# A change to a kernel

A Trainium2 kernel in raw Bass. Each change is traced through the code before it is run; then its result is given, and at the end why.

## The inputs

From the reference program:

~~~python
kernel_name = 'mk_lm_tower_d1_tok_ids1024_r4_47531c'
~~~

The reference program's inputs, by name, type and shape:

~~~text
x: int32 [32, 128]
L0_tok_weight: float32 [50257, 256]
L0_attn_q_proj: float32 [256, 256]
L0_attn_k_proj: float32 [256, 256]
L0_attn_v_proj: float32 [256, 256]
L0_attn_o_proj: float32 [256, 256]
L0_ffn_wg: float32 [256, 8]
L0_ffn_W1: float32 [8, 256, 1024]
L0_ffn_b1: float32 [8, 1024]
L0_ffn_W2: float32 [8, 1024, 256]
L0_ffn_b2: float32 [8, 256]
~~~

## The kernel

This version passes the check below. Parts that the changes do not touch are left out, as marked.

~~~python
from contextlib import ExitStack
import concourse.bass as bass
from concourse import mybir
P = 128
F32 = mybir.dt.float32
F32R = mybir.dt.float32r
BF16 = mybir.dt.bfloat16
U32 = mybir.dt.uint32
I32 = mybir.dt.int32
ALU = mybir.AluOpType
# ... lines 11 to 17 stand in the diff
ROW = 260
class Turn:
    def __init__(self, n, off, period):
        self.n, self.off, self.period = n, off, period
        self.slot = off % period
    def times(self, per, more=0):
        base = per * self.off + more
        return base if isinstance(self.n, int) else self.n * (per * self.period) + base
    def round(self, per, more=0):
        base = per * (self.off // self.period) + more
        return base if isinstance(self.n, int) else self.n * per + base
    def back(self, k):
        return Turn(self.n, self.off - k, self.period)
def wait(engine, semaphore, value):
    if isinstance(value, int) and value <= 0:
        return
    engine.wait_ge(semaphore, value)
def hold(engine, semaphore, value):
    wait(engine, semaphore, value)
    if not isinstance(value, int):
        engine.nop(nofuse=True)
def lm_block(nc, x, table, wq, wk, wv, wo, wg, W1, b1, W2, b2, out):
    NB, S = x.shape
    D = table.shape[1]
    E, _, F = W1.shape
    H, DK = 16, D // 16
    N = NB * S
    CAP = int(N / E * 1.25) + 1
    KC = D // P
    GB = 2
    NG = NB // GB
    GT = GB * S
    QUADS = H // 4
    PARTS = 3
    KS_ROWS = 6 * DK
    SCALE = float(DK) ** -0.5
    NT = 6
    TS = -(-CAP // NT)
    TS += TS % 2
    SL = NT * TS
    NH = SL // 2
    FC = F // P
    NOWHERE = 1 << 20
    assert S == P and TS <= P and NH <= 512
    slots = nc.dram_tensor("rows_of_slots", [E * SL, ROW], F32)
    qparts = [nc.dram_tensor(f"q_parts{i}", [PARTS, D, GT], BF16) for i in range(RING)]
    kparts = [nc.dram_tensor(f"k_parts{i}", [PARTS, D, GT], BF16) for i in range(RING)]
    outf = out.rearrange("b s d -> (b s) d")
    with ExitStack() as whole:
        def sb_in(scope):
            return lambda name, shape, dt: scope.enter_context(nc.sbuf_tensor(name, shape, dt))
        sb = sb_in(whole)
        def sem(name):
            return whole.enter_context(nc.semaphore(name))
        bank = {n: whole.enter_context(nc.psum_tensor(n, [P, 512], F32))
                for n in ("S0", "S1", "C0", "C1", "PV", "M0", "M1", "M2")}
        bS = [bank["S0"], bank["S1"]]
# ... lines 75 to 81 stand in the diff
        d_raw = [sem(f"d_raw{q}") for q in range(2)]
        d_rows, d_slot, v_pos = sem("d_rows"), [sem(f"d_slot{i}") for i in range(2)], sem("v_pos")
        def load_w1(eng, e, q):
            eng.dma_start(raw[q][:, 0:KC * F].rearrange("p (k f) -> p k f", k=KC),
                          W1[bass.ds(e, 1)].rearrange("a (k p) f -> p (a k) f", p=P)).then_inc(d_raw[q], 16)
        def load_w2(eng, e, q):
            eng.dma_start(raw[q][:, KC * F:].rearrange("p (c d) -> p c d", c=FC),
                          W2[bass.ds(e, 1)].rearrange("a (c p) d -> p (a c) d", p=P)).then_inc(d_raw[q], 16)
        load_half = (load_w1, load_w2)
        routing = attention_phase(nc, sb_in, sem, locals())
        experts = expert_phase(nc, sb_in, sem, locals())
        block = whole.enter_context(nc.Block())
        @block.sync
        def _(sp):
            routing["sync"](sp)
            experts["sync"](sp)
# ... lines 98 to 113 left out
def attention_phase(nc, sb_in, sem, v):
    x, table, wq, wk, wv, wo, wg, b1, b2 = (v[n] for n in ("x", "table", "wq", "wk", "wv", "wo", "wg", "b1", "b2"))
    NB, S, D, E, H, DK, CAP, KC, GB, NG, GT, QUADS = (
        v[n] for n in ("NB", "S", "D", "E", "H", "DK", "CAP", "KC", "GB", "NG", "GT", "QUADS"))
    PARTS, KS_ROWS, SCALE, SL, FC, NOWHERE, N = (
        v[n] for n in ("PARTS", "KS_ROWS", "SCALE", "SL", "FC", "NOWHERE", "N"))
    slots, qparts, kparts, outf = (v[n] for n in ("slots", "qparts", "kparts", "outf"))
    bS, bC, bPV, bM0, bM1, bM2 = (v[n] for n in ("bS", "bC", "bPV", "bM0", "bM1", "bM2"))
    identf, biases, halfneg, raw, load_half = (
        v[n] for n in ("identf", "biases", "halfneg", "raw", "load_half"))
    BIG = float(NOWHERE)
    BLANKS = 6
    SPREAD = E * SL // 96 // BLANKS
    Q_PAIRS = ((0, 0), (1, 2), (0, 1))
    K_PAIRS = ((1, 2), (0, 0), (0, 1))
    with ExitStack() as scope:
# ... lines 130 to 138 stand in the diff
        limit = sb("limit", [P, E], F32)
        blank = raw[0][0:96, 0:SPREAD * ROW]
        wraw = raw[1][:, 0:4 * KC * D].rearrange("p (m c d) -> p m c d", m=4, c=KC)
        wh = [sb(f"wh{m}", [P, KC, D], F32R) for m in range(4)]
# ... lines 143 to 145 left out
        xi = sb("xi", [NB, S], I32)
        xf = sb("xf", [NB, S], F32)
# ... lines 148 to 151 left out
        rs1 = sb("rs1", [P, GB], F32)
        xn = sb("xn", [P, GB, D], F32)
        xth = sb("xth", [P, KC, GT], F32R)
        xtl = sb("xtl", [P, KC, GT], F32R)
        qp = sb("qp", [P, PARTS, KC, GT], BF16)
# ... lines 157 to 164 stand in the diff
        pt = [sb(f"pt{i}", [P, 4, S], F32) for i in range(4)]
        osb = [sb(f"os{i}", [P, QUADS, S], F32) for i in range(GB)]
        rec = sb("rec", [P, GB, H], F32)
        on = sb("on", [P, GB, D], F32)
        oth = sb("oth", [P, KC, GT], F32R)
        otl = sb("otl", [P, KC, GT], F32R)
# ... lines 171 to 174 left out
        x2t = sb("x2t", [P, KC, GT], F32)
# ... lines 176 to 179 left out
        dl = sb("dl", [P, GB, E], F32)
        ex = sb("ex", [P, GB, E], F32)
        se = sb("se", [P, GB], F32)
        cn = sb("cn", [P, GB, E], F32)
# ... lines 184 to 190 stand in the diff
        d_k = [sem(f"d_k{i}") for i in range(RING)]
# ... lines 192 to 197 stand in the diff
            sem("pe_" + n) for n in ("T", "Q", "K", "V", "S", "mT", "C", "PV", "OT", "oT", "O", "x2T", "lg", "rk"))
        a_xth, a_q1, a_q2, a_k1, a_k2, a_V, a_exp, a_nm, a_os, a_oth, a_x2t, a_ex = (
            sem("a_" + n) for n in ("xth", "q1", "q2", "k1", "k2", "V", "exp", "nm", "os", "oth", "x2t", "ex"))
        v_st1, v_mv1, v_ve1, v_xn, v_xtl, v_qr, v_kr, v_mx, v_rec, v_on, v_otl = (
            sem("v_" + n) for n in ("st1", "mv1", "ve1", "xn", "xtl", "qr", "kr", "mx", "rec", "on", "otl"))
        v_h1, v_st2, v_mv2, v_ve2, v_xn2, v_lmax, v_leq, v_first, v_dl, v_se, v_w = (
            sem("v_" + n) for n in ("h1", "st2", "mv2", "ve2", "xn2", "lmax", "leq", "first", "dl", "se", "w"))
        v_oh, v_cn, v_over, v_pl, v_pm, v_base = (
            sem("v_" + n) for n in ("oh", "cn", "over", "pl", "pm", "base"))
        p_q3, p_k3, p_sel, p_rs1, p_rs2 = (sem("p_" + n) for n in ("q3", "k3", "sel", "rs1", "rs2"))
        def group(n, off):
            if isinstance(n, int) and not 0 <= off < NG:
                return None
            return Turn(n, off, RING)
        LAST = NG + AHEAD
        def steps(eng, step):
            for i in range(LAST):
                step(0, i)
        def final(g):
            return g.off == NG - 1
# ... lines 218 to 221 left out
        def shift_unit(n, i, s, lag):
            d, u = divmod(s - lag, UNITS)
            return group(n, i + d), u
        S_LAG, C_LAG, PV_LAG = UNITS + 4, 2 * UNITS + 7, 3 * UNITS + 1
        def weight_columns(w, m):
            bank = (bM1, bM2, bS[0], bS[1])[m]
            if m > 1:
                return [(w[:, :, :], bank[:, :].rearrange("p (k d) -> p k d", k=KC))]
            return [(w[:, k, c * P:(c + 1) * P].rearrange("p (d j) -> p d j", d=DK),
                     bank[:, k * D:(k + 1) * D].rearrange("p (j c d) -> p c d j", c=KC, d=DK)[:, c])
                    for k in range(KC) for c in range(KC)]
        def sync(sp):
            sp.dma_start(xi[:, :], x).then_inc(d_x, 16)
            for m, w in enumerate((wq, wk, wv, wo)):
                sp.dma_start(wraw[:, m], w.rearrange("(c p) d -> p c d", p=P)).then_inc(d_w, 16)
# ... lines 237 to 245 stand in the diff
                    if first == second:
                        rows_of = rows_of.to_broadcast([DK, 2, H * GT])
                    sp.dma_start(stacked[r:KS_ROWS:3, :, :], rows_of).then_inc(done, 16)
            def step(n, i):
# ... lines 250 to 255 stand in the diff
                    hold(sp, p_k3, g.times(1, 1))
                    sp.dma_start(kparts[g.slot][:, :, :].rearrange("a (p k) t -> p a (k t)", p=P),
                                 kp[:, :, :, :].rearrange("p a k t -> p a (k t)")).then_inc(d_kw, 16)
                if g:
                    hold(sp, d_qw, g.times(16, 16))
                    stacks(qparts[g.slot], qs[g.slot], Q_PAIRS, d_q[g.slot])
                    hold(sp, d_kw, g.times(16, 16))
                    stacks(kparts[g.slot], ks[g.slot], K_PAIRS, d_k[g.slot])
                if i == 1:
                    sp.wait_ge(v_blank, 2)
                for c in range(BLANKS):
                    if i == min(c + 1, BLANKS - 1):
                        sp.dma_start(slots[:, :].rearrange("(p a m) c -> p a (m c)", p=96, a=BLANKS)[:, c], blank
                                     ).then_inc(d_init, 16)
                if i == BLANKS + 1:
                    sp.wait_ge(d_init, 16 * BLANKS)
                if BLANKS < i <= BLANKS + 4:
                    e, half = divmod(i - BLANKS - 1, 2)
                    load_half[half](sp, e, e)
                g = group(n, i - 6)
                if g:
                    hold(sp, v_h1, g.times(1, 1))
                    sp.dma_start(outf[bass.ds(g.times(GT), GT), :].rearrange("(b p) c -> p b c", p=P),
                                 h[:, bass.ds(g.times(GB), GB), 0:D]).then_inc(d_rows, 16)
# ... lines 280 to 292 stand in the diff
            pool.iota(h[:, :, D + 3].bitcast(U32), pattern=[[P, NB]], base=0, channel_multiplier=1).then_inc(g_set, 1)
            def store_slots(g, b):
                if g.off == 0:
                    pool.wait_ge(d_init, 16 * BLANKS)
                hold(pool, v_xn2, g.times(1, 1))
                hold(pool, v_w, g.times(1, 1))
                hold(pool, v_pos, g.times(1, 1))
                pool.indirect_dma_start(out=slots[:, :],
                                        out_offset=bass.IndirectOffsetOnAxis(ap=pos[g.slot % 2][:, b:b + 1], axis=0),
                                        in_=h[:, GB * g.off + b, :], in_offset=None,
                                        bounds_check=E * SL - 1, oob_is_err=False).then_inc(d_slot[g.slot % 2], 16)
            def gather(g):
                wait(pool, d_g[g % RING], 16 * GB * (g // RING))
                for b in range(GB * g, GB * g + GB):
# ... lines 307 to 318 stand in the diff
                gather(g)
            del gathers[:1]
            def step(n, i):
                for s in range(UNITS):
                    g, u = shift_unit(n, i, s, C_LAG)
                    if g:
                        buf = pt[u % 4]
                        hold(pool, a_exp, g.times(UNITS, u + 1))
                        pool.affine_select(out=buf[:, :, :], in_=buf[:, :, :], compare_op=ALU.is_ge, fill=0.0,
                                           base=0, pattern=[[0, 4], [1, S]], channel_multiplier=-1
                                           ).then_inc(p_sel, 1)
                    g = group(n, i)
                    if g and s == 2:
                        wait(pool, a_q2, g.times(1, 1))
                        pool.tensor_tensor(qp[:, 2], qr[:, :, :], qp[:, 1], ALU.subtract).then_inc(p_q3, 1)
                    if g and s == 3:
                        wait(pool, a_k2, g.times(1, 1))
                        pool.tensor_tensor(kp[:, 2], kr[:, :, :], kp[:, 1], ALU.subtract).then_inc(p_k3, 1)
                    g = group(n, i + 1)
                    if g and s == (0 if i < 2 else 5):
                        wait(pool, v_ve1, g.times(1, 1))
                        pool.tensor_tensor(rs1[:, :], ve1[:, :], halfneg[:, 0:GB], ALU.pow).then_inc(p_rs1, 1)
                    g = group(n, i - 4)
                    if g and s == 7:
                        wait(pool, v_ve2, g.times(1, 1))
                        pool.tensor_tensor(mv2[:, :, 1], ve2[:, :], halfneg[:, 0:GB], ALU.pow).then_inc(p_rs2, 1)
# ... lines 345 to 349 left out
            steps(pool, step)
        def scalar(act):
            for m in range(4):
                act.wait_ge(pe_w, m + 1)
# ... lines 354 to 359 stand in the diff
                    if g:
                        wait(act, pe_C, g.times(UNITS, u + 1))
                        wait(act, pe_PV, g.times(UNITS, u - 3))
                        act.activation(pt[u % 4][:, :, :], bC[u % 2][:, :].rearrange("p (j t) -> p j t", j=4),
                                       ACT.Exp, scale=SCALE).then_inc(a_exp, 1)
                def values(g, b):
                    if g:
                        wait(act, pe_PV, g.times(UNITS, 4 * b + 4))
                        act.activation(osb[b][:, :, :], bPV[:, :].rearrange("p (a t) -> p a t", a=QUADS),
                                       ACT.Copy).then_inc(a_os, 1)
                def first_part(g, done, src, parts, w_done, first_done):
                    wait(act, done, g.times(1, 1))
                    wait(act, w_done, g.times(16))
                    act.activation(parts[:, 0], src[:, :].rearrange("p (k t) -> p k t", k=KC), ACT.Copy
                                   ).then_inc(first_done, 1)
                def second_part(g, rest_done, parts, rest, second_done):
                    wait(act, rest_done, g.times(1, 1))
                    act.activation(parts[:, 1], rest[:, :, :], ACT.Copy).then_inc(second_done, 1)
                def from_bank(dst, src, done, g, signal):
                    wait(act, done, g.times(1, 1))
                    act.activation(dst[:, :, :], src[:, :].rearrange("p (k t) -> p k t", k=KC), ACT.Copy
                                   ).then_inc(signal, 1)
                g0, g2, g3, g4, g5, g6 = (group(n, i - k) for k in (0, 2, 3, 4, 5, 6))
# ... lines 383 to 395 left out
                if g0:
                    first_part(g0, pe_K, bM2, kp, d_kw, a_k1)
                scores(3)
                if g4:
# ... lines 400 to 405 stand in the diff
                    act.activation(nm[g2.slot][:, :], bM2[0:GB * H, 0:S], ACT.Copy, scale=-1.0).then_inc(a_nm, 1)
                    hold(act, a_nm, g2.times(1, 1))
                    hold(act, pe_C, g2.back(RING - 1).times(UNITS))
                    act.dma_start(qs[g2.slot][KS_ROWS:KS_ROWS + 1, :, :].rearrange("p h (b t) -> p (h b) t", b=GB),
                                  nm[g2.slot][:, :]).then_inc(d_sh[g2.slot], 16)
                values(g3, 0)
                scores(5)
                if g5:
                    if final(g5):
                        wait(act, pe_lg, g5.times(1))
                    from_bank(x2t, turn_bank(g5), pe_x2T, g5, a_x2t)
                scores(6)
                scores(7)
                if g0:
                    wait(act, pe_V, g0.times(1, 1))
                    wait(act, pe_PV, g0.back(RING - 1).times(UNITS))
                    act.activation(va[g0.slot][:, :, :, 0:DK].rearrange("p b h d -> p (b h) d"),
                                   bM1[:, :].rearrange("p (c d) -> p c d", d=DK), ACT.Copy).then_inc(a_V, 1)
            steps(act, step)
        def tensor(pe):
            def turn4(dst, src):
                for k in range(KC):
                    for b in range(GB):
                        at = (k * GB + b) * P
                        last = pe.transpose(dst[:, at:at + P], src[:, b, k * P:(k + 1) * P], identf[:, :])
# ... lines 431 to 443 stand in the diff
                dst = [bM1, bM2, bS[0], bS[1]][m]
                for k in range(KC):
                    for c in range(KC):
                        last = pe.transpose(dst[:, k * D + c * P:k * D + (c + 1) * P],
                                            wraw[:, m, c, k * P:(k + 1) * P], identf[:, :])
                last.then_inc(pe_w, 1)
            pe.wait_ge(d_c, 48)
            pe.transpose(bC[0][:, 0:E * (FC + KC)], bias_raw[:, :], identf[0:E * (FC + KC), 0:E * (FC + KC)]
                         ).then_inc(pe_bias, 1)
            pe.wait_ge(v_idt, 1)
            pe.wait_ge(v_xn, 1)
            turn4(bM0, xn).then_inc(pe_T, 1)
            idle_work(bPV, 7)
            pe.wait_ge(a_wh, 4)
# ... lines 458 to 467 stand in the diff
                    k = m // 3
                    last = pe.matmul(dst, lhs[a](k), rhs[b](k), start=(m == 0), stop=(m == len(pairs) - 1))
                return last
            def project(dst, m):
                for c in range(KC):
                    last = passes(dst[:, c * GT:(c + 1) * GT],
# ... lines 474 to 476 left out
            def turn_values(dst, g, b):
                wait(pe, a_os, g.times(GB, b + 1))
                for a in range(QUADS):
                    last = pe.transpose(dst[:, a * P:(a + 1) * P], osb[b][:, a, :], identf[:, :])
                last.then_inc(pe_OT, 1)
            def step(n, i):
                for s in range(UNITS):
                    idle_work(bPV if i < NG else bS[0], FILL.get((i, s), 0))
                    g, u = shift_unit(n, i, s, S_LAG)
                    if g:
# ... lines 487 to 501 stand in the diff
                        if u == 0:
                            wait(pe, d_sh[g.slot], g.round(16, 16))
                        b = u // QUADS
                        wait(pe, a_exp, g.times(UNITS, u - 1))
# ... lines 506 to 513 stand in the diff
                        wait(pe, v_h1, g.times(1))
                        wait(pe, a_V, g.times(1, 4) if group(n, i - 1) else NG)
                        turn_values(bM1, g, 1)
                    if g and s == 3:
                        wait(pe, v_on, g.times(GB, GB))
# ... lines 519 to 524 left out
                    if g and s == 7:
                        wait(pe, v_h1, g.back(4).times(1, 1))
                        wait(pe, a_V, g.times(1))
                        for b in range(GB):
                            last = passes(bM1[:, b * D:(b + 1) * D],
                                          [lambda k, t=t, b=b: t[:, k, b * S:(b + 1) * S] for t in (xth, xtl)],
# ... lines 531 to 533 left out
                    if g and s == 7:
                        if g.off == 1:
                            idle_work(bPV, 3)
# ... lines 537 to 541 left out
                    if g and s == 4:
                        wait(pe, v_mx, g.times(UNITS, UNITS))
# ... lines 544 to 546 left out
                        pe.transpose(bM2[0:GB * H, 0:S], mx[g.slot][:, :, :].rearrange("p h b -> p (h b)"), identf[:, :]).then_inc(pe_mT, 1)
                    g = group(n, i - 4)
                    if g and s == 5:
                        wait(pe, a_oth, g.times(1, 1))
                        wait(pe, v_otl, g.times(1, 1))
                        for b in range(GB):
                            last = passes(bM1[:, b * D:(b + 1) * D],
                                          [lambda k, t=t, b=b: t[:, k, b * S:(b + 1) * S] for t in (oth, otl)],
# ... lines 555 to 562 left out
                    if g and s == 6:
                        wait(pe, a_x2t, g.times(1, 1))
                        for b in range(GB):
                            for k in range(KC):
                                last = pe.matmul(logit_bank(g)[:, b * E:(b + 1) * E], x2t[:, k, b * S:(b + 1) * S],
# ... lines 568 to 570 left out
                    if g and s == 7 and final(g):
                        wait(pe, v_xn2, g.times(1, 1))
                        wait(pe, a_exp, UNITS * NG)
                        turn4(turn_bank(g), xn2).then_inc(pe_x2T, 1)
                    g = group(n, i - 6)
                    if g and s == 1:
                        wait(pe, v_oh, g.times(1, 1))
                        wait(pe, v_dl, g.times(1, 1))
                        pe.matmul(bM2[:, 0:E], trib[:, :], oh[:, 0, :], start=True, stop=True)
                        pe.matmul(bM2[:, E:2 * E], trib[:, :], oh[:, 1, :], start=True, stop=False)
                        pe.matmul(bM2[:, E:2 * E], onesb[:, :], oh[:, 0, :], start=False, stop=True)
                        pe.matmul(bM2[:, 2 * E:3 * E], onesb[:, :], oh[:, 0, :], start=True, stop=False)
                        pe.matmul(bM2[:, 2 * E:3 * E], onesb[:, :], oh[:, 1, :], start=False, stop=True
# ... lines 584 to 595 left out
                    g, u = shift_unit(n, i, s, PV_LAG)
                    if g:
                        b = u // QUADS
                        if u == 0:
                            wait(pe, a_V, g.times(1, 1))
                        if u % QUADS == 0:
                            wait(pe, a_os, g.times(GB, b))
                        wait(pe, p_sel, g.times(UNITS, u + 1))
                        for j in range(4):
                            hh = (u % QUADS) * 4 + j
                            last = pe.matmul(bPV[32 * j:32 * j + 32, (u % QUADS) * S:(u % QUADS + 1) * S],
                                             va[g.slot][:, b, hh, :], pt[u % 4][:, j, :], start=True, stop=True)
                        last.then_inc(pe_PV, 1)
            steps(pe, step)
            idle_work(bS[0], 44)
        def vector(dve):
            dve.wait_ge(d_x, 16)
# ... lines 613 to 626 stand in the diff
            dve.tensor_scalar(limit[:, :], eps_of[:, 0:E], float(SL), float(CAP - 1), ALU.mult, ALU.add
                              ).then_inc(v_cst, 1)
            dve.memset(blank, 0.0).then_inc(v_blank, 1)
            dve.wait_ge(v_blank, 1)
            dve.memset(blank.rearrange("p (m c) -> p m c", c=ROW)[:, :, D + 3].bitcast(U32), NOWHERE).then_inc(v_blank, 1)
            def low_weights(m):
                dve.wait_ge(a_wh, m + 1)
                for (dst, src), (high, _) in zip(weight_columns(wl[m], m), weight_columns(wh[m], m)):
                    last = dve.tensor_tensor(dst, src, high.bitcast(F32), ALU.subtract)
                last.then_inc(v_wl, 1)
            def stats(g, st, mv, ve, s_st, s_mv, s_ve):
# ... lines 638 to 640 left out
                hold(dve, s_st, g.times(1, 1))
# ... lines 642 to 646 left out
            def normalise(g, dst, mv, rs, done):
                for b in range(GB):
                    last = dve.tensor_scalar(dst[:, b, :],
                                             h[:, bass.ds(g.times(GB, b), 1), 0:D].rearrange("p a d -> p (a d)"),
                                             mv[:, b, 0:1], rs(b), ALU.subtract, ALU.mult)
                last.then_inc(done, 1)
            def stats1(g):
                wait(dve, d_g[g.slot], g.round(16 * GB, 16 * GB))
                hold(dve, v_xn, g.times(1))
                stats(g, st1, mv1, ve1, v_st1, v_mv1, v_ve1)
            def norm1(g):
                wait(dve, p_rs1, g.times(1, 1))
                normalise(g, xn, mv1, lambda b: rs1[:, b:b + 1], v_xn)
            g0 = group(0, 0)
            stats1(g0)
            low_weights(0)
            norm1(g0)
            for m in (1, 2, 3):
# ... lines 665 to 671 stand in the diff
                    if g:
                        wait(dve, pe_S, g.times(UNITS, u + 1))
                        dve.tensor_reduce(mx[g.slot][:, 4 * (u % QUADS):4 * (u % QUADS) + 4, u // QUADS],
                                          bS[u % 2][:, :].rearrange("p (j t) -> p j t", j=4), AX_X, ALU.max
                                          ).then_inc(v_mx, 1)
                def low_part(g, dst, src, high, high_done, signal):
                    wait(dve, high_done, g.times(1, 1))
                    dve.tensor_tensor(dst[:, :, :], src[:, :].rearrange("p (k t) -> p k t", k=KC),
# ... lines 680 to 685 left out
                def divide(g, b, bank):
                    src = bank[:, :].rearrange("p (h c) -> p h c", h=H)
# ... lines 688 to 690 left out
                    dve.tensor_tensor(on[:, b, :].rearrange("p (h d) -> p h d", h=H), src[:, :, 0:DK],
                                      rec[:, b, :].unsqueeze(2).to_broadcast([P, H, DK]), ALU.mult
                                      ).then_inc(v_on, 1)
                def second_norm(g):
                    if g:
                        wait(dve, p_rs2, g.times(1, 1))
# ... lines 697 to 710 left out
                if g6:
                    place(g6)
                if g0:
                    rest_of(g0, bM0, qp, qr, a_q1, p_q3, v_qr)
# ... lines 715 to 717 left out
                if g0:
                    rest_of(g0, bM2, kp, kr, a_k1, p_k3, v_kr)
# ... lines 720 to 738 left out
                if g4:
                    wait(dve, v_h1, g4.times(1, 1))
                    hold(dve, v_xn2, g4.times(1))
# ... lines 742 to 748 left out
            def spread(t):
                return t[:, :].unsqueeze(2).to_broadcast([P, GB, E])
# ... lines 751 to 768 left out
            def place(g):
# ... lines 770 to 772 left out
                dve.tensor_tensor(cn[:, :, :], rk, base[:, :].unsqueeze(1).to_broadcast([P, GB, E]), ALU.add
                                  ).then_inc(v_cn, 1)
                wait(dve, v_cn, g.times(1, 1))
                dve.tensor_tensor(base[:, :], bM2[:, GB * E:(GB + 1) * E], base[:, :], ALU.add).then_inc(v_base, 1)
                dve.tensor_tensor(over[:, :, :], cn[:, :, :], limit[:, :].unsqueeze(1).to_broadcast([P, GB, E]),
# ... lines 778 to 784 left out
                wait(dve, d_slot[g.slot % 2], 16 * GB * (g.off // 2))
                with nc.allow_low_precision(reason="slot numbers are whole and far below 2**24"):
                    dve.tensor_reduce(pos[g.slot % 2][:, :], pm[:, :, :], AX_X, ALU.add).then_inc(v_pos, 1)
            steps(dve, step)
        return {"sync": sync, "gpsimd": gpsimd, "scalar": scalar, "tensor": tensor, "vector": vector}
def expert_phase(nc, sb_in, sem, v):
# ... lines 791 to 798 stand in the diff
    back_bank = [bC[0], bC[1]]
    NU = 2 * FC
    DOWN = 2 * KC
    TURNS = NT // 2
# ... lines 803 to 805 left out
    with ExitStack() as scope:
        sb = sb_in(scope)
        hh = sb("hh", [P, FC, SL], F32R)
# ... lines 809 to 818 left out
        d_xs = [sem(f"d_xs{q}") for q in range(2)]
        d_first = [sem(f"d_first{r}") for r in range(TURNS)]
        d_out = [sem(f"d_out{j}") for j in range(NT)]
        e_turn, e_up, e_down, e_back = sem("e_turn"), sem("e_up"), sem("e_down"), sem("e_back")
        a_xh, a_weh, a_gelu, a_hh, a_yt = (sem("a_" + n) for n in ("xh", "weh", "gelu", "hh", "yt"))
        v_exn, v_xl, v_wel, v_hl, v_ys = (sem("v_" + n) for n in ("exn", "xl", "wel", "hl", "ys"))
        def expert(n, off):
            if isinstance(n, int) and not 0 <= off < E:
                return None
            return Turn(n, off, 2)
# ... lines 829 to 831 left out
        def sync(sp):
            def load_rows(e):
                sp.dma_start(xs[e.slot][:, :, :], slots[bass.ds(e.times(SL), SL), :].rearrange("(p j) c -> p j c", j=NT)
                             ).then_inc(d_xs[e.slot], 16)
            sp.wait_ge(d_rows, 16 * NG)
            for i in range(2):
                sp.wait_ge(d_slot[i], 16 * NG)
            rows_of = slots[0:SL, :].rearrange("(p j) c -> p j c", j=NT)
            for r in range(TURNS):
                sp.dma_start(xs[0][:, 2 * r:2 * r + 2, :], rows_of[:, 2 * r:2 * r + 2, :]).then_inc(d_first[r], 16)
            load_rows(expert(0, 1))
            def step(n, i):
                e, e2 = expert(n, i), expert(n, i + 2)
                if e2:
                    hold(sp, a_weh, e.times(PIECES, PIECES))
                    hold(sp, v_wel, e.times(PIECES, PIECES))
                    for load in load_half:
                        load(sp, e2.times(1), e2.slot)
                    for j in range(NT):
                        hold(sp, d_out[j], e.times(16, 16))
                    load_rows(e2)
            steps(sp, step)
            for j in range(NT):
                sp.wait_ge(d_out[j], 16 * E)
        def gpsimd(pool):
            def step(n, i):
                e = expert(n, i)
                for j in range(NT):
                    hold(pool, v_ys, e.times(NT, j + 1))
# ... lines 861 to 866 left out
        def scalar(act):
            def split(e, c):
                q = e.slot
                wait(act, d_raw[q], e.round(32, 32))
                wait(act, e_down, e.back(1).times(DOWN))
                act.activation(wh[q][:, c * PC:(c + 1) * PC], raw[q][:, c * PC:(c + 1) * PC], ACT.Copy
                               ).then_inc(a_weh, 1)
            def turned(e, r):
                wait(act, e_turn, e.times(TURNS, r + 1))
                act.activation(xh[e.slot][:, :, 2 * r * TS:2 * (r + 1) * TS],
                               turn_bank[r % 2][:, 0:KC * 2 * TS].rearrange("p (k t) -> p k t", k=KC), ACT.Copy
# ... lines 878 to 884 left out
            def step(n, i):
                e, e1 = expert(n, i), expert(n, i + 1)
                def rounded(u):
# ... lines 888 to 891 left out
                    act.activation(hh[:, f, cols], gl[u % 4][:, :], ACT.Copy).then_inc(a_hh, 1)
                for u in range(NU):
                    wait(act, e_up, e.times(NU, u + 1))
                    hold(act, v_hl, e.times(NU, u - 3))
                    act.activation(gl[u % 4][:, :], up_bank[u % 4][:, 0:NH], ACT.Gelu,
                                   bias=biases[:, bass.ds(e.times(FC, u % FC), 1)]).then_inc(a_gelu, 1)
# ... lines 898 to 901 left out
                for v, count in enumerate((3, 2, 2, 1)):
                    if e1:
                        for _ in range(count):
# ... lines 905 to 907 left out
                    hold(act, e_back, e.times(NT))
                    act.activation(yt[:, c, half * NH:(half + 1) * NH], down_bank[v % 2][:, 0:NH], ACT.Identity,
                                   bias=biases[:, bass.ds(e.times(KC, E * FC + c), 1)]).then_inc(a_yt, 1)
# ... lines 911 to 913 left out
        def tensor(pe):
            def turn(e, r):
                wait(pe, v_exn, e.times(NT, 2 * r + 2))
                wait(pe, v_xl, e.times(TURNS, r // 2))
                for k in range(KC):
                    for j in range(2):
                        at = (k * 2 + j) * TS
                        last = pe.transpose(turn_bank[r % 2][:, at:at + TS], xn[:, 2 * r + j, k * P:(k + 1) * P],
                                            identf[0:TS, 0:TS])
                last.then_inc(e_turn, 1)
            def back(e, j):
# ... lines 925 to 927 left out
                    wait(pe, a_gelu, e.times(NU, NU))
                for c in range(KC):
                    last = pe.transpose(back_bank[j % 2][0:TS, c * P:(c + 1) * P], yt[:, c, j * TS:(j + 1) * TS],
                                        identf[:, :])
# ... lines 932 to 938 stand in the diff
            def step(n, i):
                e, e0, e1 = expert(n, i), expert(n, i - 1), expert(n, i + 1)
                q = e.slot
                w1 = [w[q][:, 0:KC * F].rearrange("p (k f) -> p k f", k=KC) for w in (wh, wl)]
                w2 = [w[q][:, KC * F:].rearrange("p (c d) -> p c d", c=FC) for w in (wh, wl)]
                xt = [xh[q], xl[q]]
                ht = [hh, hl]
                three = ((0, 0), (0, 1), (1, 0))
                for u in range(NU):
# ... lines 948 to 954 left out
                    for m, (k, a, b) in enumerate(terms):
# ... lines 956 to 964 left out
                for v in range(DOWN):
# ... lines 966 to 970 left out
                    for m, (c, a, b) in enumerate(terms):
# ... lines 972 to 982 left out
        def vector(dve):
            def split(e, c):
                q = e.slot
                wait(dve, a_weh, e.times(PIECES, c + 1))
                dve.tensor_tensor(wl[q][:, c * PC:(c + 1) * PC], raw[q][:, c * PC:(c + 1) * PC],
                                  wh[q][:, c * PC:(c + 1) * PC].bitcast(F32), ALU.subtract).then_inc(v_wel, 1)
            def normalise(e, j):
                rows_of = xs[e.slot]
                if e.off == 0:
                    dve.wait_ge(d_first[j // 2], 16)
                wait(dve, d_xs[e.slot], e.round(16, 16) if e.slot else e.round(16))
                wait(dve, e_turn, e.times(TURNS))
                dve.tensor_scalar(xn[:, j, :], rows_of[:, j, 0:D], rows_of[:, j, D + 1:D + 2],
                                  rows_of[:, j, D + 2:D + 3], ALU.subtract, ALU.mult).then_inc(v_exn, 1)
            def turned(e, r):
                wait(dve, a_xh, e.times(TURNS, r + 1))
                at = slice(2 * r * TS, 2 * (r + 1) * TS)
                dve.tensor_tensor(xl[e.slot][:, :, at],
                                  turn_bank[r % 2][:, 0:KC * 2 * TS].rearrange("p (k t) -> p k t", k=KC),
                                  xh[e.slot][:, :, at].bitcast(F32), ALU.subtract).then_inc(v_xl, 1)
# ... lines 1003 to 1063 left out
~~~

## The check

Each version is built for the chip and then run in the instruction-level simulator with its race detector on. The run must end, and the outputs must be finite and agree with the reference within bounds. A version can fail by a data race, a semaphore race, a deadlock, NaN or inf, wrong values, a read of memory that it has not written, or a refusal by the build. The simulator fills memory that was never written with NaN and refuses most reads of bytes that still belong to an earlier tile.

## Change 1, to the kernel above

~~~diff
--- before.py
+++ after.py
@@ -11,7 +11,8 @@
 ACT = mybir.ActivationFunctionType
 AX_X = mybir.AxisListType.X
 EPS = 1e-5
-MASKED = -1e30
+Q_MASK = tuple(2.0 ** e for e in (116, 90, 64, 38, 12))
+K_MASK = tuple(-(2.0 ** e) for e in (-93, -67, -41, -15, 11))
 RING = 4
 UNITS = 8
 AHEAD = 6
@@ -75,7 +76,7 @@
         bC = [bank["C0"], bank["C1"]]
         bPV, bM0, bM1, bM2 = bank["PV"], bank["M0"], bank["M1"], bank["M2"]
         identf = sb("identf", [P, P], F32)
-        trib, maskb = sb("trib", [P, P], BF16), sb("maskb", [P, 4, S], BF16)
+        trib, constb = sb("trib", [P, P], BF16), sb("constb", [P, 4, S], BF16)
         raw = [sb(f"w_raw{q}", [P, 2 * KC * F], F32) for q in range(2)]
         biases = sb("biases", [P, E * (FC + KC)], F32)
         halfneg = sb("halfneg", [P, 8], F32)
@@ -130,9 +131,10 @@
         sb = sb_in(scope)
         h = sb("h", [P, NB, ROW], F32)
         pos = [sb(f"pos{i}", [P, GB], U32) for i in range(2)]
-        identb = sb("identb", [P, P], BF16)
-        trib, maskb = v["trib"], v["maskb"]
+        trib, constb = v["trib"], v["constb"]
         onesb = sb("onesb", [P, P], BF16)
+        qmask = sb("qmask", [P, S], BF16)
+        kmask = sb("kmask", [P, S], BF16)
         eps_of = sb("eps_of", [P, GB * E], I32)
         iota8 = sb("iota8", [P, GB, E], F32)
         base = sb("base", [P, E], F32)
@@ -157,8 +159,8 @@
         kp = sb("kp", [P, PARTS, KC, GT], BF16)
         qr = sb("qr", [P, KC, GT], F32)
         kr = sb("kr", [P, KC, GT], F32)
-        qs = [sb(f"qs{i}", [KS_ROWS + 1, H, GT], BF16) for i in range(RING)]
-        ks = [sb(f"ks{i}", [KS_ROWS + 1, H, GT], BF16) for i in range(RING)]
+        qs = [sb(f"qs{i}", [P, H, GT], BF16) for i in range(RING)]
+        ks = [sb(f"ks{i}", [P, H, GT], BF16) for i in range(RING)]
         va = [sb(f"va{i}", [P, GB, H, 2 * DK], F32) for i in range(RING)]
         mx = [sb(f"mx{i}", [P, H, GB], F32) for i in range(RING)]
         nm = [sb(f"nm{i}", [GB * H, S], BF16) for i in range(RING)]
@@ -184,7 +186,7 @@
         over = sb("over", [P, GB, E], F32)
         pl = sb("pl", [P, GB, E], F32)
         pm = sb("pm", [P, GB, E], F32)
-        d_x, d_w, d_c, d_init, d_ones, v_ones = (sem(n) for n in ("d_x", "d_w", "d_c", "d_init", "d_ones", "v_ones"))
+        d_x, d_w, d_c, d_init, v_ones = (sem(n) for n in ("d_x", "d_w", "d_c", "d_init", "v_ones"))
         d_g = [sem(f"d_g{i}") for i in range(RING)]
         d_qw, d_kw = sem("d_qw"), sem("d_kw")
         d_q = [sem(f"d_q{i}") for i in range(RING)]
@@ -192,6 +194,8 @@
         d_sh = [sem(f"d_sh{i}") for i in range(RING)]
         d_rows, d_slot, v_pos = v["d_rows"], v["d_slot"], v["v_pos"]
         g_set, g_cst, v_cst = sem("g_set"), sem("g_cst"), sem("v_cst")
+        p_qmask, p_kmask, a_fixed = sem("p_qmask"), sem("p_kmask"), sem("a_fixed")
+        d_zero = sem("d_zero")
         v_xf, pe_id, v_idt, pe_w, a_wh, v_wl = (sem(n) for n in ("v_xf", "pe_id", "v_idt", "pe_w", "a_wh", "v_wl"))
         pe_bias, v_bias, v_blank = sem("pe_bias"), sem("v_bias"), sem("v_blank")
         pe_T, pe_Q, pe_K, pe_V, pe_S, pe_mT, pe_C, pe_PV, pe_OT, pe_oT, pe_O, pe_x2T, pe_lg, pe_rk = (
@@ -237,9 +241,6 @@
             sp.dma_start(wgs[:, :, :], wg.rearrange("(k p) e -> p k e", p=P)).then_inc(d_c, 16)
             sp.dma_start(bias_raw[0:E * FC, :], b1.rearrange("e (c p) -> (e c) p", p=P)).then_inc(d_c, 16)
             sp.dma_start(bias_raw[E * FC:, :], b2.rearrange("e (c p) -> (e c) p", p=P)).then_inc(d_c, 16)
-            sp.wait_ge(v_ones, 1)
-            for i in range(RING):
-                sp.dma_start(ks[i][KS_ROWS:KS_ROWS + 1, :, :], onesb[0:H * GT // P, :]).then_inc(d_ones, 16)
             def stacks(parts, stacked, pairs, done):
                 for r, (first, second) in enumerate(pairs):
                     rows_of = parts[first:second + 1:max(second - first, 1)].rearrange("a (d r) t -> d a (r t)", d=DK)
@@ -250,6 +251,8 @@
                 g = group(n, i)
                 if g:
                     hold(sp, pe_C, g.back(RING - 1).times(UNITS))
+                    if g.off >= RING:
+                        sp.dma_start(qs[g.slot][KS_ROWS:KS_ROWS + 1, :, :], qmask[0:H * GT // P, :]).then_inc(d_zero, 16)
                     hold(sp, p_q3, g.times(1, 1))
                     sp.dma_start(qparts[g.slot][:, :, :].rearrange("a (p k) t -> p a (k t)", p=P),
                                  qp[:, :, :, :].rearrange("p a k t -> p a (k t)")).then_inc(d_qw, 16)
@@ -280,13 +283,11 @@
             steps(sp, step)
         def gpsimd(pool):
             pool.memset(identf[:, :], 0.0).then_inc(g_cst, 1)
-            pool.memset(maskb[:, :, :], 0.0).then_inc(g_cst, 1)
+            pool.memset(constb[:, :, :], 1.0).then_inc(g_cst, 1)
             pool.memset(trib[:, :], 1.0).then_inc(g_cst, 1)
             pool.wait_ge(g_cst, 3)
             pool.affine_select(out=identf[:, :], in_=identf[:, :], compare_op=ALU.not_equal, fill=1.0, base=0,
                                pattern=[[-1, P]], channel_multiplier=1).then_inc(g_set, 1)
-            pool.affine_select(out=maskb[:, :, :], in_=maskb[:, :, :], compare_op=ALU.is_ge, fill=MASKED, base=0,
-                               pattern=[[0, 4], [-1, S]], channel_multiplier=1).then_inc(g_set, 1)
             pool.affine_select(out=trib[:, :], in_=trib[:, :], compare_op=ALU.is_ge, fill=0.0, base=0,
                                pattern=[[1, P]], channel_multiplier=-1).then_inc(g_set, 1)
             pool.iota(eps_of[:, :], pattern=[[0, GB], [1, E]], base=0, channel_multiplier=0).then_inc(g_set, 1)
@@ -307,12 +308,36 @@
                     pool.indirect_dma_start(out=h[:, b, 0:D], out_offset=None, in_=table,
                                             in_offset=bass.IndirectOffsetOnAxis(ap=idt[:, b:b + 1], axis=0)
                                             ).then_inc(d_g[g % RING], 16)
+            def mask_rows():
+                per, at = len(Q_MASK), KS_ROWS + 1
+                pool.memset(qmask[:, :], Q_MASK[-1]).then_inc(p_qmask, 1)
+                pool.memset(kmask[:, :], K_MASK[-1]).then_inc(p_kmask, 1)
+                for n, c in enumerate(range(per - 1, -1, -1)):
+                    pool.wait_ge(p_kmask, n + 1)
+                    pool.affine_select(out=kmask[:, :], in_=kmask[:, :], compare_op=ALU.is_ge,
+                                       fill=K_MASK[c - 1] if c else 0.0, base=per * at - c - 1, pattern=[[1, S]],
+                                       channel_multiplier=-per).then_inc(p_kmask, 1)
+                    pool.wait_ge(p_qmask, n + 1)
+                    pool.affine_select(out=qmask[:, :], in_=qmask[:, :], compare_op=ALU.is_ge,
+                                       fill=Q_MASK[c - 1] if c else 0.0, base=per * at - c, pattern=[[1, S]],
+                                       channel_multiplier=-per).then_inc(p_qmask, 1)
+                pool.wait_ge(p_kmask, per + 1)
+                pool.affine_select(out=kmask[:, :], in_=kmask[:, :], compare_op=ALU.is_ge, fill=1.0, base=-at,
+                                   pattern=[[0, S]], channel_multiplier=1).then_inc(p_kmask, 1)
+                pool.wait_ge(p_qmask, per + 1)
+                pool.affine_select(out=qmask[:, :], in_=qmask[:, :], compare_op=ALU.is_ge, fill=0.0,
+                                   base=per - 1 - per * at, pattern=[[-1, S]], channel_multiplier=per
+                                   ).then_inc(p_qmask, 1)
+                pool.wait_ge(p_qmask, per + 2)
+                pool.affine_select(out=qmask[:, :], in_=qmask[:, :], compare_op=ALU.is_ge, fill=0.0, base=-at,
+                                   pattern=[[0, S]], channel_multiplier=1).then_inc(p_qmask, 1)
             gathers = list(range(NG))
             pool.wait_ge(v_idt, 1)
             for g in gathers[:2]:
                 gather(g)
             del gathers[:2]
-            pool.wait_ge(v_cst, 2)
+            mask_rows()
+            pool.wait_ge(v_cst, 1)
             pool.wait_ge(v_ve1, 1)
             pool.tensor_tensor(rs1[:, :], ve1[:, :], halfneg[:, 0:GB], ALU.pow).then_inc(p_rs1, 1)
             for g in gathers[:1]:
@@ -354,6 +379,12 @@
                 for dst, src in weight_columns(wh[m], m):
                     last = act.activation(dst, src, ACT.Copy)
                 last.then_inc(a_wh, 1)
+            def fixed_rows(i):
+                for stack, rows_of, done, count in ((qs[i], qmask, p_qmask, 3), (ks[i], kmask, p_kmask, 2)):
+                    act.wait_ge(done, len(Q_MASK) + count)
+                    act.activation(stack[KS_ROWS:, :, :].rearrange("p h (b t) -> p (h b) t", b=GB),
+                                   rows_of[KS_ROWS:, :].unsqueeze(1).to_broadcast([P - KS_ROWS, H * GB, S]), ACT.Copy
+                                   ).then_inc(a_fixed, 1)
             def step(n, i):
                 def scores(s):
                     g, u = shift_unit(n, i, s, C_LAG)
@@ -400,6 +431,9 @@
                     from_bank(oth, bM1, pe_oT, g4, a_oth)
                 if g0:
                     second_part(g0, v_kr, kp, kr, a_k2)
+                if i < 2:
+                    for place in (2 * i, 2 * i + 1):
+                        fixed_rows(place)
                 scores(4)
                 if g2:
                     wait(act, pe_mT, g2.times(1, 1))
@@ -431,13 +465,13 @@
                 return last
             def idle_work(bank, count):
                 for _ in range(count):
-                    pe.matmul(bank[:, :], trib[:, :], maskb[:, :, :], start=True, stop=True)
+                    pe.matmul(bank[:, :], trib[:, :], constb[:, :, :], start=True, stop=True)
             FILL = {(1, 1): 6, (1, 4): 18, (NG + 3, 1): 4, (NG + 3, 3): 3, (NG + 3, 5): 6, (NG + 3, 6): 3,
                     (NG + 3, 7): 6, (NG + 4, 1): 2, (NG + 4, 6): 2, (NG + 5, 1): 4}
             pe.wait_ge(g_set, 1)
             pe.wait_ge(v_xf, 1)
             pe.transpose(bM0[:, 0:NB], xf[:, :], identf[0:NB, 0:NB]).then_inc(pe_id, 1)
-            pe.wait_ge(g_set, 3)
+            pe.wait_ge(g_set, 2)
             idle_work(bPV, 9)
             pe.wait_ge(d_w, 64)
             for m in range(4):
@@ -458,10 +492,9 @@
             pe.wait_ge(v_wl, 4)
             pe.wait_ge(v_idt, 1)
             pe.wait_ge(v_bias, 1)
-            pe.wait_ge(v_cst, 5)
+            pe.wait_ge(v_cst, 4)
             pe.wait_ge(v_ones, 1)
-            pe.wait_ge(d_ones, 16 * RING)
-            pe.wait_ge(g_set, 5)
+            pe.wait_ge(g_set, 4)
             def passes(dst, lhs, rhs):
                 pairs = [(a, b) for k in range(KC) for a, b in ((0, 0), (0, 1), (1, 0))]
                 for m, (a, b) in enumerate(pairs):
@@ -487,15 +520,15 @@
                         if u == 0:
                             wait(pe, d_q[g.slot], g.round(48, 48))
                             wait(pe, d_k[g.slot], g.round(48, 48))
+                            wait(pe, a_fixed, 2 * min(g.off + 1, RING))
+                            wait(pe, d_zero, 16 * (g.off + 1 - RING))
                         dst, b = bS[u % 2], u // QUADS
                         wait(pe, v_mx, g.times(UNITS, u - 1))
-                        pe.matmul(dst[:, :], identb[:, :], maskb[:, :, :], start=True, stop=False)
                         for j in range(4):
                             hh = (u % QUADS) * 4 + j
                             last = pe.matmul(dst[:, j * S:(j + 1) * S],
-                                             qs[g.slot][0:KS_ROWS, hh, b * S:(b + 1) * S],
-                                             ks[g.slot][0:KS_ROWS, hh, b * S:(b + 1) * S],
-                                             start=False, stop=(j == 3))
+                                             qs[g.slot][:, hh, b * S:(b + 1) * S],
+                                             ks[g.slot][:, hh, b * S:(b + 1) * S], start=True, stop=True)
                         last.then_inc(pe_S, 1)
                     g, u = shift_unit(n, i, s, C_LAG)
                     if g:
@@ -506,8 +539,8 @@
                         for j in range(4):
                             hh = (u % QUADS) * 4 + j
                             last = pe.matmul(bC[u % 2][:, j * S:(j + 1) * S],
-                                             ks[g.slot][:, hh, b * S:(b + 1) * S],
-                                             qs[g.slot][:, hh, b * S:(b + 1) * S], start=True, stop=True)
+                                             ks[g.slot][0:KS_ROWS + 1, hh, b * S:(b + 1) * S],
+                                             qs[g.slot][0:KS_ROWS + 1, hh, b * S:(b + 1) * S], start=True, stop=True)
                         last.then_inc(pe_C, 1)
                     g = group(n, i - 4)
                     if g and s == 2:
@@ -613,14 +646,12 @@
             dve.tensor_copy(xf[:, :], xi[:, :]).then_inc(v_xf, 1)
             dve.memset(halfneg[:, :], -0.5).then_inc(v_cst, 1)
             dve.memset(onesb[:, :], 1.0).then_inc(v_ones, 1)
-            dve.wait_ge(g_set, 1)
-            dve.tensor_copy(identb[:, :], identf[:, :]).then_inc(v_cst, 1)
             dve.wait_ge(pe_id, 1)
             dve.tensor_copy(idt[:, :], bM0[:, 0:NB]).then_inc(v_idt, 1)
             for i in range(RING):
                 last = dve.memset(va[i][:, :, :, DK:2 * DK], 1.0)
             last.then_inc(v_cst, 1)
-            dve.wait_ge(g_set, 5)
+            dve.wait_ge(g_set, 4)
             dve.tensor_scalar(iota8[:, :, :], eps_of[:, :].rearrange("p (b e) -> p b e", b=GB), -float(E), None,
                               ALU.add).then_inc(v_cst, 1)
             dve.tensor_scalar(base[:, :], eps_of[:, 0:E], float(SL), -1.0, ALU.mult, ALU.add).then_inc(v_base, 1)
@@ -665,7 +696,7 @@
                 low_weights(m)
             dve.wait_ge(pe_bias, 1)
             dve.tensor_copy(biases[:, :], bC[0][:, 0:E * (FC + KC)]).then_inc(v_bias, 1)
-            dve.wait_ge(v_cst, 5)
+            dve.wait_ge(v_cst, 4)
             def step(n, i):
                 def maxima(s):
                     g, u = shift_unit(n, i, s, S_LAG)
@@ -791,8 +822,8 @@
     D, E, KC, F, FC, SL, NT, TS, NH, N = (v[n] for n in ("D", "E", "KC", "F", "FC", "SL", "NT", "TS", "NH", "N"))
     slots, outf, d_rows, d_slot, v_pos, NG = (v[n] for n in ("slots", "outf", "d_rows", "d_slot", "v_pos", "NG"))
     bS, bC, bPV, bM0, bM1, bM2 = (v[n] for n in ("bS", "bC", "bPV", "bM0", "bM1", "bM2"))
-    identf, biases, raw, d_raw, load_half, trib, maskb = (
-        v[n] for n in ("identf", "biases", "raw", "d_raw", "load_half", "trib", "maskb"))
+    identf, biases, raw, d_raw, load_half, trib, constb = (
+        v[n] for n in ("identf", "biases", "raw", "d_raw", "load_half", "trib", "constb"))
     up_bank = [bS[0], bS[1], bC[0], bC[1]]
     down_bank = [bPV, bM2]
     turn_bank = [bM0, bM1]
@@ -932,7 +963,7 @@
                 last.then_inc(e_back, 1)
             def idle_work(count):
                 for _ in range(count):
-                    pe.matmul(bPV[:, :], trib[:, :], maskb[:, :, :], start=True, stop=True)
+                    pe.matmul(bPV[:, :], trib[:, :], constb[:, :, :], start=True, stop=True)
             for r in range(TURNS - 1):
                 turn(expert(0, 0), r)
             idle_work(6)
~~~

### Trace

1. The hunks in order.
 - Constants: `MASKED` goes; `Q_MASK` and `K_MASK` come.
 - `maskb` becomes `constb`, and `identb` goes; `qmask` and `kmask`, bf16 [P, S], are added.
 - `qs` and `ks` grow from KS_ROWS + 1 partitions to P.
 - Semaphores: `d_ones` goes; `p_qmask`, `p_kmask`, `a_fixed` and `d_zero` come.
 - SP: the DMAs of ones into `ks` go. A DMA of zeros into row KS_ROWS of `qs` is added for `g.off >= RING`.
 - Pool: `constb` is set to 1.0, one select goes, `mask_rows` is added, and the `v_cst` wait falls to 1.
 - ACT: `fixed_rows` runs in steps 0 and 1.
 - PE: the waits on `g_set` and `v_cst` are renumbered. The score matmul uses all rows without the mask matmul, waits for `a_fixed` and `d_zero`, and the C matmul is cut to KS_ROWS + 1 rows.
 - DVE: the `identb` copy and its wait go; counts are renumbered.
 - Expert phase: the rename only.

2. Sizes. `blank` has 96 partitions and `qmask[0:H * GT // P]` has 16*256/128 = 32 rows. The printed slices fit D = 256, so DK = 16, KS_ROWS = 96, KC = 2. `fixed_rows` then covers partitions 96 to 127, a start at 96 with 32 partitions. Per partition, `qs` and `ks` keep the same free bytes, and the small tiles change by +512 - 256 bytes. Space closes.

3. Does the mask built by `mask_rows` give the causal triangle? Take r = p - 97. For `kmask`, pass c keeps s >= 5r + c + 1. From c = 4 down to 0 this leaves K[4] for s >= 5r+5, K[j-1] for s = 5r+j with j in 1..4, and 0 for s <= 5r. For `qmask`, the passes leave Q[c] at t = 5r + c. The select with base `per - 1 - per * at` zeroes t > 5r+4, and t < 5r is already 0. Thus each query uses one row.
 The product at j = c+1 is -(2^(116-93)) = -2^23, the same for each c. The largest magnitude is 2^116 * 2^11 = 2^127, finite in fp32. For an allowed key, the largest term is 2^(90-93) = 0.125. Those scores feed only `mx`, whose negated value is a softmax shift, so 0.125 cancels. The C matmul stops at row 96 and never sees the mask rows; `affine_select` on `pt` still masks it. r = 25 covers t = 125 to 127, p = 122, within 128. Values close.

4. Row 96. The last `kmask` select gives 1.0 for p < 97, so row 96 of `ks` is ones, replacing the DMA of `onesb`. The last `qmask` select zeroes p < 97, so row 96 of `qs` starts at 0 and rows 0 to 31, the DMA source, are 0 too. Both are written under those names before any read: ACT waits for `p_qmask` 5+3 = 8 (1+5+2 increments) and `p_kmask` 7 (1+5+1).

5. Renumbered counts. `g_set` now comes from identf, trib, eps_of and the `h` iota: 4. `g_set` 2 means identf and trib, and `constb` is covered because Pool waited for `g_cst` 3 first. `v_cst` comes from halfneg, va, iota8 and limit: 4, and the Pool wait for 1 means halfneg. DVE's dropped wait on identf guarded only the copy that left. These close.

6. Does `fixed_rows` meet the first S in time? Places 0 and 1 run at i = 0 and give `a_fixed` 4; places 2 and 3 run at i = 1 and give 8. PE waits for 2, 4, 6, 8. S of group 0 starts at 8i+s = 12, after ACT's work. Pool emits `mask_rows` before its steps and waits on nothing of ACT there, so no cycle forms. The later shift DMA into row 96 follows `pe_mT`, which follows all maxima and S, so its overwrite is ordered.

7. How many groups are there? SP loads expert weights at BLANKS < i <= BLANKS + 4, so i = 10 must exist. LAST = NG + 6 must therefore be at least 11, giving NG >= 5. The two `d_slot` totals of 16*NG each need NG even, so NG >= 6. The new branch `g.off >= RING` runs for groups 4 and 5 at least.

8. Are the bytes of the zero DMA ordered? For group 4, `hold(sp, pe_C, ...)` is 8*(4-3) = 8, so all C reads of group 0 are over, and these had waited for `d_sh`. PE waits for `d_zero` 16 before S of group 4. The memory itself looks guarded if that wait means what it says.

9. Does `d_zero >= 16` mean that group 4's DMA has landed? There is a single semaphore: group 4 adds 16, group 5 adds 16, and PE waits for `16 * (g.off + 1 - RING)`, that is 16, then 32. The Trainium skill's page on DMA says a completion is up to 16 separate increments, that two DMAs in flight on one semaphore can fill each other's count, and that one issuing queue does not order completions. So group 5's DMA must not start until group 4's has finished.
 What precedes it on SP? In step 4 after the zero DMA come `p_q3`, `d_qw`, `p_k3`, `d_kw` and the stacks; none waits for `d_zero`. Step 5 opens with `pe_C` at 8*2 = 16 and issues at once.

10. Can `pe_C` = 16 carry `d_zero` >= 16 from PE? C of group 1, unit 7 falls where 8i + s - 23 = 15, at 38 (i = 4, s = 6). S of group 4, unit 0 falls where 8i + s - 12 = 32, at 44 (i = 5, s = 4). PE reaches its first `d_zero` wait after it has released SP's second DMA. ACT, DVE and Pool never wait on `d_zero`. So the two DMAs may both be in flight when PE waits for 16, and increments of either can meet the wait. The neighbours differ: `d_q`, `d_k`, `d_sh` and `d_g` are kept per slot, and `d_qw` and `d_kw` are awaited by SP itself before the next one.

11. Weighing. Mask values, counts, fixed rows and space close. The shared `d_zero` with partial waits is unordered from group 5 on, by structure and on every schedule. A stale row 96 read is only a possible consequence, since the DMA is normally long landed. The forecast is a semaphore race reported on `d_zero`.

Verdict before the run: it fails with a semaphore race (chance of passing: 12 in 100).

### Result

The version passed the check.

## Why change 1 passed

A near version failed with a data race:

~~~text
RaceCondition: Serialization hazard (Pool instruction with Q7 core 6 reading SBUF partitions 96-111 then Pool instruction with Q7 core 0 reading SBUF partitions 96-111): the earlier instruction is Pool instruction #36 and engine Pool is only synchronized with Pool instructions through #34 when the current instruction issues; two Q7 cores both reading, or both writing, the same 16 SBUF partitions at the same time can corrupt data and hang the Pool engine (seen on trn2 hardware). Make the Pool engine wait for the earlier instruction's completion before it issues the current one.
Earlier instruction:
[cut]
~~~

From that version to this one (the hunks that bear on the fault; 10 others are left out):

~~~diff
--- before.py
+++ after.py
@@ -307,29 +310,26 @@
                                             ).then_inc(d_g[g % RING], 16)
             def mask_rows():
-                per = chain = len(Q_MASK)
+                per, at = len(Q_MASK), KS_ROWS + 1
                 pool.memset(qmask[:, :], Q_MASK[-1]).then_inc(p_qmask, 1)
                 pool.memset(kmask[:, :], K_MASK[-1]).then_inc(p_kmask, 1)
-                for n, c in enumerate(range(chain - 1, -1, -1)):
+                for n, c in enumerate(range(per - 1, -1, -1)):
                     pool.wait_ge(p_kmask, n + 1)
                     pool.affine_select(out=kmask[:, :], in_=kmask[:, :], compare_op=ALU.is_ge,
-                                       fill=K_MASK[c - 1] if c else 0.0, base=per * KS_ROWS - c - 1, pattern=[[1, S]],
+                                       fill=K_MASK[c - 1] if c else 0.0, base=per * at - c - 1, pattern=[[1, S]],
                                        channel_multiplier=-per).then_inc(p_kmask, 1)
                     pool.wait_ge(p_qmask, n + 1)
                     pool.affine_select(out=qmask[:, :], in_=qmask[:, :], compare_op=ALU.is_ge,
-                                       fill=Q_MASK[c - 1] if c else 0.0, base=per * KS_ROWS - c, pattern=[[1, S]],
+                                       fill=Q_MASK[c - 1] if c else 0.0, base=per * at - c, pattern=[[1, S]],
                                        channel_multiplier=-per).then_inc(p_qmask, 1)
-                pool.wait_ge(p_kmask, chain + 1)
-                pool.affine_select(out=kmask[:, :], in_=kmask[:, :], compare_op=ALU.is_ge, fill=1.0, base=P - 2,
-                                   pattern=[[0, S]], channel_multiplier=-1).then_inc(p_kmask, 1)
-                pool.wait_ge(p_qmask, chain + 1)
+                pool.wait_ge(p_kmask, per + 1)
+                pool.affine_select(out=kmask[:, :], in_=kmask[:, :], compare_op=ALU.is_ge, fill=1.0, base=-at,
+                                   pattern=[[0, S]], channel_multiplier=1).then_inc(p_kmask, 1)
+                pool.wait_ge(p_qmask, per + 1)
                 pool.affine_select(out=qmask[:, :], in_=qmask[:, :], compare_op=ALU.is_ge, fill=0.0,
-                                   base=per - 1 - per * KS_ROWS, pattern=[[-1, S]], channel_multiplier=per
+                                   base=per - 1 - per * at, pattern=[[-1, S]], channel_multiplier=per
                                    ).then_inc(p_qmask, 1)
-            def fixed_rows(i):
-                for stack, rows_of, end, done in ((qs[i], qmask, P - 1, p_qmask), (ks[i], kmask, P, p_kmask)):
-                    pool.wait_ge(done, len(Q_MASK) + 2)
-                    pool.tensor_copy(stack[KS_ROWS:end, :, :].rearrange("p h (b t) -> p (h b) t", b=GB),
-                                     rows_of[KS_ROWS:end, :].unsqueeze(1).to_broadcast([end - KS_ROWS, H * GB, S])
-                                     ).then_inc(p_fixed, 1)
+                pool.wait_ge(p_qmask, per + 2)
+                pool.affine_select(out=qmask[:, :], in_=qmask[:, :], compare_op=ALU.is_ge, fill=0.0, base=-at,
+                                   pattern=[[0, S]], channel_multiplier=1).then_inc(p_qmask, 1)
             gathers = list(range(NG))
             pool.wait_ge(v_idt, 1)
@@ -353,6 +360,4 @@
                         wait(pool, a_k2, g.times(1, 1))
                         pool.tensor_tensor(kp[:, 2], kr[:, :, :], kp[:, 1], ALU.subtract).then_inc(p_k3, 1)
-                        if i < RING:
-                            fixed_rows(i)
                     g = group(n, i + 1)
                     if g and s == (0 if i < 2 else 5):
@@ -375,4 +380,10 @@
                     last = act.activation(dst, src, ACT.Copy)
                 last.then_inc(a_wh, 1)
+            def fixed_rows(i):
+                for stack, rows_of, done, count in ((qs[i], qmask, p_qmask, 3), (ks[i], kmask, p_kmask, 2)):
+                    act.wait_ge(done, len(Q_MASK) + count)
+                    act.activation(stack[KS_ROWS:, :, :].rearrange("p h (b t) -> p (h b) t", b=GB),
+                                   rows_of[KS_ROWS:, :].unsqueeze(1).to_broadcast([P - KS_ROWS, H * GB, S]), ACT.Copy
+                                   ).then_inc(a_fixed, 1)
             def step(n, i):
                 def scores(s):
@@ -421,4 +432,7 @@
                 if g0:
                     second_part(g0, v_kr, kp, kr, a_k2)
+                if i < 2:
+                    for place in (2 * i, 2 * i + 1):
+                        fixed_rows(place)
                 scores(4)
                 if g2:
~~~

What broke in the near version is the filling of partitions 96 to 126 of `qs` and 96 to 127 of `ks`. The near version did it on Pool: `pool.tensor_copy(stack[KS_ROWS:end, ...` reading `rows_of[KS_ROWS:end, :]`, straight after the full-height subtract `kp[:, 2]`, waiting only for the masks. Pool cores count from the operand's start partition. In a start-0 instruction core 6 has 96-111; in the copy core 0 has them. The message reports that overlap, with Pool synchronized only through #34. The later of the pair is the copy, since no other printed Pool compute instruction starts at partition 96; the earlier, #36, is likely that subtract. The message supplies the rule.

The passing version does this on ACT: `act.activation(stack[KS_ROWS:, ...`, after waits of 8 and 7 on the masks. Every printed Pool compute instruction now starts at partition 0, so core 6 keeps 96-111 in all of them.

`d_zero` is closed too. After group 4's zero DMA, SP issues the `qparts` write on the same queue and stops at `hold(sp, d_qw, g.times(16, 16))`. That write has 128 outer rows on both sides, so by the Trainium skill's DMA page k = 16. Each engine's strongly ordered increment lands only after its earlier writes, the zero row and its `d_zero` count included. Group 5's zero DMA comes later. Whether the simulator reasons this way is not shown.

On a chip. No chip run of this version is shown, and a pass in the simulator leaves that open.

The trace in hindsight. Step 9 went wrong. It listed `d_qw` among SP's waits and dismissed all of them because "none waits for `d_zero`". It took one half of the DMA page, that a queue does not order completions, and left the strongly ordered increment unchecked. `qparts[g.slot][:, :, :].rearrange("a (p k) t -> p a (k t)", p=P)` gives 128 outer rows, and `qp` has 128 partitions, so k = 16. `hold(sp, d_qw, g.times(16, 16))` requires 80 for group 4, and SP itself waits between successive `d_qw` writes, so that count is clean. Step 10's claim that two zero DMAs may be in flight together, and step 11's "on every schedule", fall with it.

No step compared the start partitions of neighbouring Pool instructions, where the near version failed. The recounts in steps 2, 3, 5, 6 and 7 hold.

To carry over. When several DMAs on one HWDGE queue share a semaphore, check whether the issuing engine waits in between for a later k = 16 DMA on that queue, since its ordered increments cover earlier writes. When fill work moves onto or off Pool, compare the operands' start partitions with those of unwaited Pool neighbours.
